# A change to a kernel

A Trainium2 kernel in Tile. Each change is traced through the code before it is run; then its result is given, and at the end why.

## The inputs

The reference program's inputs, by name, type and shape:

~~~text
L0_attn_x: float32 [8, 512, 128]
L0_attn_Wqkv: float32 [384, 128]
L0_attn_Wo: float32 [128, 128]
L0_ffn_Wqkv: float32 [6, 128, 3072]
L0_ffn_q_scale: float32 [6, 64]
L0_ffn_k_scale: float32 [6, 64]
L0_ffn_Wo: float32 [6, 1024, 128]
L0_ffn_ln_g: float32 [6, 128]
L0_ffn_ln_b: float32 [6, 128]
L0_ffn_W1: float32 [6, 128, 682]
L0_ffn_b1: float32 [6, 682]
L0_ffn_W2: float32 [6, 341, 128]
L0_ffn_b2: float32 [6, 128]
~~~

## The kernel

This version passes the check below.

~~~python
import math
from contextlib import ExitStack
import concourse.bass as bass
import concourse.tile as tile
from concourse import mybir
from concourse._compat import with_exitstack
from concourse.masks import make_identity
F32 = mybir.dt.float32
BF16 = mybir.dt.bfloat16
AF = mybir.ActivationFunctionType
ALU = mybir.AluOpType
AX = mybir.AxisListType
PSUM = bass.MemoryType.PSUM
P = 128
N = 512
NT = N // P
D = 128
H = 16
Q = 32
DH = D // H
NUM_ITER = 4
STJ_EPS = 1e-6
FAR = 1e18
DHL = 64
INNER = H * DHL
NPAIR = H // 2
WIN = 32
QB = 64
KB = QB + WIN
NQ = N // QB
HH = H // 2
HC = HH * DHL
NEG = -1e30
QK_SCALE = 8.0
LNSC = 2.0**20
DI = int(D * 4 * 2 / 3)
CH = [(c, min(P, DI - c)) for c in range(0, DI, P)]
NCH = len(CH)
@with_exitstack
def tile_kernel(
    ctx: ExitStack,
    tc: tile.TileContext,
    x: bass.AP,
    a_wqkv: bass.AP,
    a_wo: bass.AP,
    f_wqkv: bass.AP,
    f_qs: bass.AP,
    f_ks: bass.AP,
    f_wo: bass.AP,
    f_g: bass.AP,
    f_b: bass.AP,
    f_w1: bass.AP,
    f_b1: bass.AP,
    f_w2: bass.AP,
    f_b2: bass.AP,
    rot: bass.AP,
    out: bass.AP,
):
    nc = tc.nc
    NB = x.shape[0]
    DEPTH = f_wqkv.shape[0]
    const = ctx.enter_context(tc.tile_pool(name="const", bufs=1))
    ident = const.tile([P, P], F32, name="ident")
    make_identity(nc, ident)
    ident_h = const.tile([P, P], BF16, name="ident_h")
    nc.gpsimd.tensor_copy(ident_h, ident)
    eps_ln = const.tile([P, 1], F32, name="eps_ln")
    nc.gpsimd.memset(eps_ln, 1e-5)
    dram = ctx.enter_context(tc.tile_pool(name="dram", bufs=1, space=bass.MemoryType.DRAM))
    x2 = [dram.tile([N, D], F32, name=f"x2{b}") for b in range(NB)]
    xT = const.tile([P, NB, N], F32, name="xT")
    nc.scalar.preload_act_table_set("natural_log_exp_and_others")
    def normalized_T(pool, ppool, xb, dst):
        st = pool.tile([P, NT, 6], F32, name="st")
        mv = pool.tile([P, NT, 2], F32, name="mv")
        for c in range(NT):
            nc.vector.bn_stats(st[:, c, :], xb[:, c, :])
            nc.vector.bn_aggr(mv[:, c, :], st[:, c, :])
        rstd = pool.tile([P, NT], F32, name="rstd")
        nc.scalar.activation(rstd, mv[:, :, 1], AF.Ln, bias=eps_ln)
        nc.scalar.activation(rstd, rstd, AF.Exp, scale=-0.5)
        xn = pool.tile([P, NT, D], F32, name="xn", bufs=1)
        pt = ppool.tile([P, N], F32, name="pt", tag="misc")
        for c in range(NT):
            nc.vector.tensor_scalar(
                xn[:, c, :], xb[:, c, :], mv[:, c, 0:1], rstd[:, c : c + 1],
                ALU.subtract, ALU.mult,
            )
            nc.tensor.transpose(pt[:, c * P : (c + 1) * P], xn[:, c, :], ident)
        nc.scalar.copy(dst, pt)
    with ExitStack() as c1:
        k1 = c1.enter_context(tc.tile_pool(name="k1", bufs=1))
        bt = c1.enter_context(tc.tile_pool(name="bt", bufs=2))
        sp = c1.enter_context(tc.tile_pool(name="sp", bufs=1))
        dp = c1.enter_context(tc.tile_pool(name="dp", bufs=2))
        tr = c1.enter_context(tc.tile_pool(name="tr", bufs=2))
        sm = c1.enter_context(tc.tile_pool(name="sm", bufs=4))
        ps_s = c1.enter_context(tc.tile_pool(name="ps_s", bufs=4, space=PSUM))
        ps_t = c1.enter_context(tc.tile_pool(name="ps_t", bufs=2, space=PSUM))
        ps_m = c1.enter_context(tc.tile_pool(name="ps_m", bufs=1, space=PSUM))
        ps_o = c1.enter_context(tc.tile_pool(name="ps_o", bufs=1, space=PSUM))
        jmask = k1.tile([P, 4], F32, name="jmask")
        nc.gpsimd.memset(jmask, 1.0 / math.sqrt(DH))
        jm4 = k1.tile([P, 4, 4], F32, name="jm4")
        nc.gpsimd.memset(jm4, 0.0)
        for g in range(4):
            for j in range(4):
                nc.gpsimd.affine_select(
                    out=jm4[:, g, j : j + 1], in_=jmask[:, j : j + 1],
                    pattern=[[0, 1]], base=-(32 * g + 8 * j), channel_multiplier=1,
                    compare_op=ALU.is_ge, fill=0.0,
                )
                nc.gpsimd.affine_select(
                    out=jm4[:, g, j : j + 1], in_=jm4[:, g, j : j + 1],
                    pattern=[[0, 1]], base=32 * g + 8 * j + 7, channel_multiplier=-1,
                    compare_op=ALU.is_ge, fill=0.0,
                )
        nc.vector.tensor_reduce(
            jmask, jm4.rearrange("p g j -> p j g"), axis=AX.X, op=ALU.max
        )
        tri = k1.tile([P, Q], F32, name="tri")
        nc.gpsimd.memset(tri, 1.0)
        for g in range(3, -1, -1):
            for cols, fill in ((-1, 0.0), (0, 1.0))[: 2 if g else 1]:
                nc.gpsimd.affine_select(
                    out=tri, in_=tri, pattern=[[cols, Q]], base=-Q * g, channel_multiplier=1,
                    compare_op=ALU.is_ge, fill=fill,
                )
        far = k1.tile([P, N], F32, name="far")
        nc.gpsimd.memset(far, 0.0)
        nc.vector.tensor_scalar(far[:, N - Q : N], tri, 1.0, -FAR, ALU.subtract, ALU.mult)
        w_in = tr.tile([P, 4, D], F32, name="w_in", tag="dT")
        nc.sync.dma_start(w_in[:, 0:3, :], a_wqkv.rearrange("(c p) d -> p c d", p=P))
        nc.sync.dma_start(w_in[:, 3, :], a_wo)
        wT = k1.tile([P, 4, D], F32, name="wT")
        pw = ps_m.tile([P, N], F32, name="pw", tag="misc")
        for c in range(4):
            nc.tensor.transpose(pw[:, c * P : (c + 1) * P], w_in[:, c, :], ident)
        nc.scalar.copy(wT.rearrange("p c d -> p (c d)"), pw)
        xs = []
        def load_x():
            if len(xs) < NB:
                xb = bt.tile([P, NT, D], F32, name="xb", bufs=3)
                nc.sync.dma_start(xb, x[len(xs)].rearrange("(c p) d -> p c d", p=P))
                xs.append(xb)
        load_x()
        def project(b):
            load_x()
            xnT = bt.tile([P, N], F32, name="xnT", bufs=1)
            normalized_T(bt, ps_m, xs[b], xnT)
            qj = bt.tile([P, 4, N], F32, name="qj", bufs=1)
            pq = ps_m.tile([P, N], F32, name="pq", tag="misc")
            nc.tensor.matmul(pq, lhsT=wT[:, 0, :], rhs=xnT, start=True, stop=True)
            for j in range(4):
                nc.vector.tensor_scalar(
                    qj[:, j, :], pq, jmask[:, j : j + 1], None, ALU.mult
                )
            kn = bt.tile([P, N], F32, name="kn", bufs=1)
            pk = ps_m.tile([P, N], F32, name="pk", tag="misc")
            nc.tensor.matmul(pk, lhsT=wT[:, 1, :], rhs=xnT, start=True, stop=True)
            nc.scalar.activation(kn, pk, AF.Copy, scale=-1.0)
            va = bt.tile([P, NT, H, 32], F32, name="va")
            nc.gpsimd.memset(va[:, :, :, DH : DH + 1], 1.0)
            nc.gpsimd.memset(va[:, :, :, DH + 1 : 32], 0.0)
            pv = ps_m.tile([P, N], F32, name="pv", tag="misc")
            for c in range(NT):
                nc.tensor.matmul(
                    pv[:, c * P : (c + 1) * P], lhsT=xnT[:, c * P : (c + 1) * P],
                    rhs=wT[:, 2, :], start=True, stop=True,
                )
            nc.vector.tensor_copy(
                va[:, :, :, 0:DH], pv.rearrange("p (c h d) -> p c h d", c=NT, h=H)
            )
            return qj, kn, va
        def keys(W, a):
            return W - Q * (3 - a)
        def pieces(d, W):
            at = [sum(keys(W, c) for c in range(a)) for a in range(5)]
            return [d[:, at[a] : at[a + 1]] for a in range(4)]
        def block(b, rb, proj):
            W = (rb + 1) * P
            return dict(
                b=b, x=xs[b], rb=rb, W=W, proj=proj, ns=[None] * 4, nkb=rb + 1,
                dl=sm.tile([P, H], F32, name="dl"), o4=None,
            )
        def scores(t, j):
            rb, W, (qj, kn, va) = t["rb"], t["W"], t["proj"]
            ns = t["ns"][j] = sp.tile([P, 4 * W - 6 * Q], F32, name="ns", tag=f"ns{rb}{j}")
            nv = pieces(ns, W)
            mn = sm.tile([P, 4], F32, name="mn")
            s = [ps_s.tile([P, W], F32, name="s", tag="s") for a in range(4)]
            for a in range(4):
                q0 = rb * P + a * Q
                for g in range(4):
                    rows = slice(32 * g, 32 * g + 32)
                    nc.tensor.matmul(
                        s[a][rows, 0 : keys(W, a)], lhsT=qj[rows, j, q0 : q0 + Q],
                        rhs=kn[rows, 0 : keys(W, a)], start=True, stop=True,
                    )
            for a in range(4):
                nc.vector.tensor_tensor_reduce(
                    nv[a], s[a][:, 0 : keys(W, a)], far[:, N - keys(W, a) : N],
                    1.0, 3e38, ALU.add, ALU.min, mn[:, a : a + 1],
                )
            lam = sm.tile([P, 4], F32, name="lam")
            nc.vector.tensor_scalar(lam, mn, -1.0, 1.0, ALU.mult, ALU.add)
            for a in range(4):
                nc.vector.tensor_scalar(
                    nv[a], nv[a], lam[:, a : a + 1], STJ_EPS, ALU.add, ALU.max
                )
        def add_growth(t, d, j):
            W = t["W"]
            for a, (o, n) in enumerate(zip(pieces(d, W), pieces(t["ns"][j], W))):
                by = t["dl"][:, 4 * j + a : 4 * j + a + 1]
                nc.gpsimd.tensor_tensor(o, n, by.to_broadcast([P, keys(W, a)]), ALU.add)
        def newton(t, k):
            W, dl = t["W"], t["dl"]
            st = sm.tile([P, H, 2, 3], F32, name="stw")
            for j in range(4):
                ns = t["ns"][j]
                few = W <= 2 * P
                d = dp.tile([P, 4 * W - 6 * Q], F32, name="d", tag="df" if few else "d")
                dv, nv = pieces(d, W), pieces(ns, W)
                if k == 0:
                    nc.scalar.activation(d, ns, AF.Ln)
                elif few:
                    add_growth(t, d, j)
                    nc.scalar.activation(d, d, AF.Ln)
                else:
                    for a in range(4):
                        c = 4 * j + a
                        nc.scalar.activation(dv[a], nv[a], AF.Ln, bias=dl[:, c : c + 1])
                nc.scalar.activation(d, d, AF.Exp, scale=-1.0)
                for a in range(4):
                    nc.vector.bn_stats(st[:, 4 * j + a].rearrange("p u k -> p (u k)"), dv[a])
            mean = st[:, :, :, 1]
            s1 = sm.tile([P, H, 2], F32, name="s1")
            nc.vector.tensor_tensor(s1, mean, st[:, :, :, 0], ALU.mult)
            q2 = sm.tile([P, H, 2], F32, name="q2")
            nc.vector.tensor_tensor(q2, s1, mean, ALU.mult)
            nc.vector.tensor_tensor(q2, q2, st[:, :, :, 2], ALU.add)
            sw2 = sm.tile([P, H], F32, name="sw2")
            nc.vector.tensor_tensor(sw2, q2[:, :, 0], q2[:, :, 1], ALU.add)
            sw = sm.tile([P, H], F32, name="sw")
            nc.vector.scalar_tensor_tensor(
                sw, s1[:, :, 0], -1.0, s1[:, :, 1], ALU.add, ALU.add
            )
            nc.vector.reciprocal(sw2, sw2)
            nc.vector.tensor_tensor(sw, sw, sw2, ALU.mult)
            if k > 0:
                nc.vector.tensor_tensor(sw, sw, dl, ALU.add)
            nc.vector.tensor_scalar(dl, sw, 0.0, None, ALU.max)
        def attend_add(t, j):
            d = t["d"] = dp.tile([P, 4 * t["W"] - 6 * Q], F32, name="da", tag="da", bufs=3)
            if t["W"] <= 2 * P:
                add_growth(t, d, j)
        def attend_weigh(t, j):
            W, d = t["W"], t["d"]
            if W <= 2 * P:
                nc.scalar.activation(d, d, AF.Ln)
            else:
                for a, (o, n) in enumerate(zip(pieces(d, W), pieces(t["ns"][j], W))):
                    c = 4 * j + a
                    nc.scalar.activation(o, n, AF.Ln, bias=t["dl"][:, c : c + 1])
            nc.scalar.activation(d, d, AF.Exp, scale=-1.0)
            for v in pieces(d, W):
                diag = v[:, v.shape[1] - Q :]
                nc.gpsimd.tensor_tensor(diag, diag, tri, ALU.mult)
        def attend_sum(t, d, j):
            nkb, W, (qj, kn, va) = t["nkb"], t["W"], t["proj"]
            if j == 0:
                t["o4"] = bt.tile([P, 4, P], F32, name="o4")
            dT = tr.tile([P, nkb, 4, P], F32, name="dT", tag="dT")
            for a in range(4):
                d0 = sum(keys(W, c) for c in range(a))
                pt = ps_t.tile([P, nkb, P], F32, name="dTp", tag="t")
                for kb in range(nkb):
                    nc.tensor.transpose(
                        pt[:, kb, :], d[:, d0 + kb * P : d0 + (kb + 1) * P], ident
                    )
                nc.vector.tensor_copy(dT[:, :, a, :], pt)
            po = ps_o.tile([P, 4, Q], F32, name="po")
            for kb in range(nkb - 1):
                for g in range(4):
                    rows = slice(32 * g, 32 * g + 32)
                    nc.tensor.matmul(
                        po[rows, :, :], lhsT=va[:, kb, 4 * g + j, :],
                        rhs=dT[:, kb, :, rows], start=(kb == 0), stop=False,
                    )
            for a in range(4):
                seen = Q * (a + 1)
                for g in range(4):
                    rows = slice(32 * g, 32 * g + 32)
                    nc.tensor.matmul(
                        po[rows, a, :], lhsT=va[0:seen, nkb - 1, 4 * g + j, :],
                        rhs=dT[0:seen, nkb - 1, a, rows],
                        start=(nkb == 1), stop=(nkb == 1 or a == 3),
                    )
            nc.vector.tensor_copy(t["o4"][:, j, :], po.rearrange("p a q -> p (a q)"))
            if j == 3:
                attend_end(t)
                if t["rb"] == 1:
                    b, xb = t["b"], t["x"]
                    normalized_T(bt, ps_m, xb, xT[:, b, :])
                    nc.sync.dma_start(x2[b].rearrange("(c p) d -> p c d", p=P), xb)
        def attend_end(t):
            xb, rb, o4 = t["x"], t["rb"], t["o4"]
            pq = ps_m.tile([P, 4, 4, 32], F32, name="pq4", tag="misc")
            for j in range(4):
                nc.tensor.transpose(pq[:, j].rearrange("p g r -> p (g r)"), o4[:, j, :], ident)
            den = sm.tile([P, 4, 4], F32, name="den")
            nc.vector.reciprocal(den, pq[:, :, :, DH])
            o = bt.tile([P, H, DH], F32, name="o")
            nc.vector.tensor_tensor(
                o.rearrange("p (g j) d -> p j g d", j=4), pq[:, :, :, 0:DH],
                den.unsqueeze(3).to_broadcast([P, 4, 4, DH]), ALU.mult,
            )
            pT = ps_m.tile([P, P], F32, name="pT", tag="misc")
            nc.tensor.transpose(pT, o.rearrange("p h d -> p (h d)"), ident)
            oT = bt.tile([P, P], F32, name="oT")
            nc.scalar.copy(oT, pT)
            pr = ps_m.tile([P, P], F32, name="pr", tag="misc")
            nc.tensor.matmul(pr, lhsT=oT, rhs=wT[:, 3, :], start=True, stop=True)
            nc.vector.tensor_tensor(xb[:, rb, :], xb[:, rb, :], pr, ALU.add)
        work = [(b, rbs) for b in range(NB) for rbs in ((3, 0), (2, 1))]
        proj = project(0)
        nxt = [block(0, rb, proj) for rb in work[0][1]]
        for j in range(4):
            for t in nxt:
                scores(t, j)
        now, before, ready = [], [], None
        for w in range(len(work) + 1):
            before, now, nxt = now, nxt, []
            if w + 1 < len(work):
                b, rbs = work[w + 1]
                nxt = [block(b, rb, proj) for rb in rbs]
            for k in range(NUM_ITER):
                for u in range(2):
                    if before:
                        attend_add(before[u], k)
                    if nxt:
                        scores(nxt[u], k)
                    if now:
                        newton(now[u], k)
                    if ready:
                        attend_sum(*ready)
                        ready = None
                    if before:
                        attend_weigh(before[u], k)
                        ready = (before[u], before[u]["d"], k)
            if w + 2 < len(work) and work[w + 2][1][0] == 3:
                if ready:
                    attend_sum(*ready)
                    ready = None
                proj = project(work[w + 2][0])
        attend_sum(*ready)
    k2 = ctx.enter_context(tc.tile_pool(name="k2", bufs=1))
    wp = ctx.enter_context(tc.tile_pool(name="wp", bufs=1))
    wf = ctx.enter_context(tc.tile_pool(name="wf", bufs=2))
    vp = ctx.enter_context(tc.tile_pool(name="vp", bufs=2))
    qp = ctx.enter_context(tc.tile_pool(name="qp", bufs=2))
    tp = ctx.enter_context(tc.tile_pool(name="tp", bufs=2))
    ps_a = ctx.enter_context(tc.tile_pool(name="ps_a", bufs=4, space=PSUM))
    ps_b = ctx.enter_context(tc.tile_pool(name="ps_b", bufs=2, space=PSUM))
    ps_c = ctx.enter_context(tc.tile_pool(name="ps_c", bufs=1, space=PSUM))
    gate = k2.tile([P, NCH, N], F32, name="gate")
    nc.gpsimd.memset(gate[:, NCH - 1], 0.0)
    band = k2.tile([P, NT, KB], BF16, name="band")
    nc.gpsimd.memset(band, 0.0)
    for u in range(2):
        rows_u = band[u * QB : (u + 1) * QB]
        nc.gpsimd.affine_select(
            out=rows_u, in_=rows_u, pattern=[[0, NT], [1, KB]], base=0,
            channel_multiplier=-1, compare_op=ALU.is_ge, fill=NEG,
        )
        nc.gpsimd.affine_select(
            out=rows_u, in_=rows_u, pattern=[[0, NT], [-1, KB]], base=WIN,
            channel_multiplier=1, compare_op=ALU.is_ge, fill=NEG,
        )
    nc.gpsimd.memset(band[0:QB, 0, 0:WIN], NEG)
    rot_sb = k2.tile([P, 4, NT, DHL], F32, name="rot_sb")
    nc.sync.dma_start(rot_sb, rot.rearrange("t (c p) e -> p t c e", p=P))
    hd = DHL // 2
    qks = k2.tile([P, 4, DEPTH, DHL], F32, name="qks")
    for k, src in enumerate((f_qs, f_ks)):
        nc.sync.dma_start(qks[:, 2 * k], src.partition_broadcast(P))
        for u in range(2):
            nc.sync.dma_start(
                qks[:, 2 * k + 1, :, u * hd : (u + 1) * hd],
                src[:, (1 - u) * hd : (2 - u) * hd].partition_broadcast(P),
            )
    NV = 3 + 2 * NCH
    rows = tp.tile([DEPTH, NV, P], F32, name="rows", tag="prT")
    nc.vector.memset(rows, 0.0)
    for k, src in enumerate((f_g, f_b, f_b2)):
        nc.sync.dma_start(rows[:, k, :], src)
    for u in range(2):
        for k, (c0, cn) in enumerate(CH):
            nc.sync.dma_start(
                rows[:, 3 + u * NCH + k, 0:cn], f_b1[:, u * DI + c0 : u * DI + c0 + cn]
            )
    vec = k2.tile([P, NV, DEPTH], F32, name="vec")
    pvec = ps_a.tile([P, NV, DEPTH], F32, name="pvec", tag="mm")
    for k in range(NV):
        nc.tensor.transpose(pvec[:, k, :], rows[:, k, :], ident[:DEPTH, :DEPTH])
    nc.vector.tensor_copy(vec, pvec)
    def load_qkv(l, hv):
        w = wp.tile([P, 3, HC], F32, name="wqkv", tag=f"wqkv{hv}")
        for k in range(3):
            c0 = k * INNER + hv * HC
            nc.sync.dma_start(w[:, k, :], f_wqkv[l][:, c0 : c0 + HC])
        return w
    def load_wo(l, hv):
        wo = wp.tile([P, NPAIR // 2, D], F32, name="wo", tag=f"wo{hv}")
        nc.sync.dma_start(wo, f_wo[l][hv * HC : (hv + 1) * HC, :].rearrange("(c p) d -> p c d", p=P))
        return wo
    def tables(l):
        tab = wp.tile([P, 4, NT, DHL], F32, name="tab", bufs=2)
        root = math.sqrt(LNSC)
        for k in range(4):
            nc.vector.scalar_tensor_tensor(
                tab[:, k], rot_sb[:, k], root * QK_SCALE if k < 2 else root,
                qks[:, k, l, :].unsqueeze(1).to_broadcast([P, NT, DHL]), ALU.mult, ALU.mult,
            )
        return tab
    def load_ffn_weights(l):
        w1 = wf.tile([P, 2 * DI], F32, name="w1")
        nc.sync.dma_start(w1, f_w1[l])
        w2 = wf.tile([P, NCH, D], F32, name="w2")
        for k, (c0, cn) in enumerate(CH):
            nc.sync.dma_start(w2[:cn, k, :], f_w2[l][c0 : c0 + cn, :])
        return w1, w2
    def shifted(b, name):
        xs = tp.tile([P, N], F32, name=name)
        hf = D // 2
        nc.gpsimd.tensor_copy(xs[0:hf, :], xT[0:hf, b, :])
        nc.gpsimd.memset(xs[hf:D, 0:1], 0.0)
        nc.gpsimd.tensor_copy(xs[hf:D, 1:N], xT[hf:D, b, 0 : N - 1])
        return xs
    def begin(l, b, hv, xs):
        qn = [qp.tile([P, NT, HH, DHL], F32, name=f"qn{t}") for t in range(2)]
        v = vp.tile([P, NT, HC], F32, name="v", bufs=1)
        v3 = vp.tile([KB, NQ, HC], F32, name="v3")
        return dict(l=l, b=b, hv=hv, xs=xs, qn=qn, v=v, v3=v3)
    def prepare_qk(g, wqkv, tab, c):
        xs = g["xs"]
        lhsT = xs[:, c * P : (c + 1) * P]
        ss = tp.tile([P, 2, HH], F32, name="ss", bufs=3)
        for t in range(2):
            m = ps_a.tile([P, HH, DHL], F32, name="m", tag="mm")
            nc.tensor.matmul(
                m.rearrange("p h e -> p (h e)"), lhsT=lhsT, rhs=wqkv[:, t, :],
                start=True, stop=True,
            )
            sq = tp.tile([P, HH, DHL], F32, name="sq")
            nc.scalar.activation(sq, m, AF.Square)
            nc.vector.tensor_reduce(ss[:, t, :], sq, axis=AX.X, op=ALU.add)
            qc = g["qn"][t][:, c]
            nc.vector.tensor_tensor(
                qc, m, tab[:, 2 * t, c, :].unsqueeze(1).to_broadcast([P, HH, DHL]), ALU.mult
            )
            qr = tp.tile([P, HH, 2, hd], F32, name="qr")
            mh = m.rearrange("p h (u e) -> p h u e", u=2)
            for u in range(2):
                sw = tab[:, 2 * t + 1, c, u * hd : (u + 1) * hd]
                nc.vector.tensor_tensor(
                    qr[:, :, u, :], mh[:, :, 1 - u, :],
                    sw.unsqueeze(1).to_broadcast([P, HH, hd]), ALU.mult,
                )
            nc.gpsimd.tensor_tensor(qc, qc, qr.rearrange("p h u e -> p h (u e)"), ALU.add)
        gelus()
        nc.vector.tensor_scalar(ss, ss, 1e-24, None, ALU.max)
        nc.scalar.activation(ss, ss, AF.Ln, scale=LNSC)
        nc.scalar.activation(ss, ss, AF.Exp, scale=-0.5)
        for t in range(2):
            qc = g["qn"][t][:, c]
            nc.gpsimd.tensor_tensor(
                qc, qc, ss[:, t, :].unsqueeze(2).to_broadcast([P, HH, DHL]), ALU.mult
            )
    def prepare_v(g, wqkv, c):
        xs, v = g["xs"], g["v"]
        lhsT = xs[:, c * P : (c + 1) * P]
        pv = ps_a.tile([P, HC], F32, name="pv2", tag="mm")
        nc.tensor.matmul(
            pv, lhsT=lhsT, rhs=wqkv[:, 2, :],
            start=True, stop=True,
        )
        nc.scalar.copy(v[:, c, :], pv)
    def spread(g):
        v, v3 = g["v"], g["v3"]
        nc.gpsimd.memset(v3[0:WIN, 0, :], 0.0)
        for u in range(2):
            nc.sync.dma_start(v3[WIN:KB, u::2, :], v[u * QB : (u + 1) * QB])
        nc.sync.dma_start(v3[0:WIN, 1::2, :], v[QB - WIN : QB])
        nc.sync.dma_start(v3[0:WIN, 2::2, :], v[P - WIN : P, 0 : NT - 1])
    def turn(a):
        g, p = a["g"], a["p"]
        a["qT"] = qT = []
        for t in range(2):
            pt = ps_a.tile([P, N], F32, name="ptq", tag="mm")
            for c in range(NT):
                nc.tensor.transpose(
                    pt[:, c * P : (c + 1) * P],
                    g["qn"][t][:, c, 2 * p : 2 * p + 2, :].rearrange("p h e -> p (h e)"), ident,
                )
            q = tp.tile([P, N], F32, name=f"qT{t}")
            nc.scalar.copy(q, pt)
            qT.append(q)
    def weigh(a):
        qT = a["qT"]
        a["pr"] = pr = tp.tile([P, 2, NT, KB], F32, name="pr", bufs=3)
        nm = tp.tile([P, 2, NT], F32, name="nm")
        s = [ps_b.tile([P, NT, KB], F32, name="s2") for e in range(2)]
        for e in range(2):
            nc.tensor.matmul(
                s[e].rearrange("p c k -> p (c k)"), lhsT=ident_h,
                rhs=band.rearrange("p c k -> p (c k)"), start=True, stop=False,
            )
        for n in range(NQ):
            c, u = n // 2, n % 2
            k0 = max(n * QB - WIN, 0)
            for e in range(2):
                hr = slice(e * DHL, (e + 1) * DHL)
                nc.tensor.matmul(
                    s[e][u * QB : (u + 1) * QB, c, KB - (n + 1) * QB + k0 : KB],
                    lhsT=qT[0][hr, n * QB : (n + 1) * QB], rhs=qT[1][hr, k0 : (n + 1) * QB],
                    start=False, stop=(n >= NQ - 2),
                )
        for e in range(2):
            nc.vector.tensor_reduce(nm[:, e], s[e], axis=AX.X, op=ALU.max, negate=True)
            nc.vector.tensor_tensor(
                pr[:, e], s[e], nm[:, e].unsqueeze(2).to_broadcast([P, NT, KB]), ALU.add
            )
        flat = pr.rearrange("p e c k -> p (e c) k")
        nc.scalar.activation(flat, flat, AF.Exp)
    def share(a):
        flat = a["pr"].rearrange("p e c k -> p (e c) k")
        rs = tp.tile([P, 2 * NT], F32, name="rs")
        nc.vector.tensor_reduce(rs, flat, axis=AX.X, op=ALU.add)
        nc.vector.reciprocal(rs, rs)
        nc.gpsimd.tensor_tensor(
            flat, flat, rs.unsqueeze(2).to_broadcast([P, 2 * NT, KB]), ALU.mult
        )
    def turn_weights(a):
        pr = a["pr"]
        a["prT"] = prT = tp.tile([KB, 2, NT, P], F32, name="prT")
        for e in range(2):
            pT = ps_a.tile([KB, NT, P], F32, name="pT2", tag="mm")
            for c in range(NT):
                nc.tensor.transpose(pT[:, c, :], pr[:, e, c, :], ident)
            nc.scalar.copy(prT[:, e], pT)
    def gather(a):
        g, p, prT = a["g"], a["p"], a["prT"]
        po = ps_c.tile([P, N], F32, name="po2")
        for n in range(NQ):
            for e in range(2):
                h = 2 * p + e
                nc.tensor.matmul(
                    po[e * DHL : (e + 1) * DHL, n * QB : (n + 1) * QB],
                    lhsT=g["v3"][:, n, h * DHL : (h + 1) * DHL],
                    rhs=prT[:, e, n // 2, (n % 2) * QB : (n % 2 + 1) * QB],
                    start=True, stop=True,
                )
        a["oT"] = oT = tp.tile([P, N], F32, name="oT2")
        nc.scalar.copy(oT, po)
    def leave(a, wo, acc):
        g, p, oT = a["g"], a["p"], a["oT"]
        pp = g["hv"] * (NPAIR // 2) + p
        nc.tensor.matmul(
            acc, lhsT=wo[:, p, :], rhs=oT, start=(pp == 0), stop=(pp == NPAIR - 1)
        )
    waiting = []
    def gelus():
        if waiting:
            flat = waiting.pop().rearrange("p k n -> p (k n)")
            tc.no_sync_barrier()
            nc.scalar.activation(flat, flat, AF.Gelu)
            nc.scalar.preload_act_table_set("natural_log_exp_and_others")
            tc.no_sync_barrier()
    def feed_forward(b, l, w1, w2):
        xs = shifted(b, "xf")
        yield
        px = ps_a.tile([P, NT, D], F32, name="px", tag="mm")
        for c in range(NT):
            nc.tensor.transpose(px[:, c, :], xs[:, c * P : (c + 1) * P], ident)
        xt = tp.tile([P, NT, D], F32, name="xt", bufs=1)
        nc.scalar.copy(xt, px)
        st = tp.tile([P, NT, 6], F32, name="st")
        mv = tp.tile([P, NT, 2], F32, name="mv")
        for c in range(NT):
            nc.vector.bn_stats(st[:, c, :], xt[:, c, :])
            nc.vector.bn_aggr(mv[:, c, :], st[:, c, :])
        yield
        rn = tp.tile([P, NT], F32, name="rn")
        nc.scalar.activation(rn, mv[:, :, 1], AF.Ln, bias=eps_ln)
        nc.scalar.activation(rn, rn, AF.Exp, scale=-0.5)
        for c in range(NT):
            nc.vector.tensor_scalar(
                xt[:, c, :], xt[:, c, :], mv[:, c, 0:1], rn[:, c : c + 1],
                ALU.subtract, ALU.mult,
            )
        yield
        pn = ps_a.tile([P, N], F32, name="pn", tag="mm")
        for c in range(NT):
            nc.tensor.transpose(pn[:, c * P : (c + 1) * P], xt[:, c, :], ident)
        xn = tp.tile([P, N], F32, name="xn_ffn", bufs=1)
        nc.scalar.activation(
            xn, pn, AF.Identity, bias=vec[:, 1, l : l + 1], scale=vec[:, 0, l : l + 1]
        )
        yield
        for k, (c0, cn) in enumerate(CH):
            gp = ps_a.tile([P, N], F32, name="gp", tag="mm")
            nc.tensor.matmul(
                gp[:cn], lhsT=w1[:, DI + c0 : DI + c0 + cn], rhs=xn, start=True, stop=True
            )
            nc.vector.tensor_scalar(
                gate[:cn, k], gp[:cn], vec[:cn, 3 + NCH + k, l : l + 1], None, ALU.add
            )
        waiting.append(gate)
        yield
        for k, (c0, cn) in enumerate(CH):
            ap = ps_a.tile([P, N], F32, name="ap", tag="mm")
            nc.tensor.matmul(
                ap[:cn], lhsT=w1[:, c0 : c0 + cn], rhs=xn, start=True, stop=True
            )
            nc.vector.scalar_tensor_tensor(
                gate[:cn, k], ap[:cn], vec[:cn, 3 + k, l : l + 1], gate[:cn, k],
                ALU.add, ALU.mult,
            )
        tc.no_sync_barrier()
        yield
        y = ps_a.tile([P, N], F32, name="y2", tag="mm")
        for k, (c0, cn) in enumerate(CH):
            nc.tensor.matmul(
                y, lhsT=w2[:cn, k, :], rhs=gate[:cn, k], start=(k == 0), stop=(k == NCH - 1)
            )
        nc.vector.scalar_tensor_tensor(
            xT[:, b, :], y, vec[:, 2, l : l + 1], xT[:, b, :], ALU.add, ALU.add
        )
        if l == DEPTH - 1:
            xr = tp.tile([P, NT, D], F32, name="xr")
            nc.sync.dma_start(xr, x2[b].rearrange("(c p) d -> p c d", p=P))
            yield
            pf = ps_a.tile([P, NT, D], F32, name="pf", tag="mm")
            for c in range(NT):
                nc.tensor.transpose(pf[:, c, :], xT[:, b, c * P : (c + 1) * P], ident)
            nc.vector.tensor_tensor(xr, xr, pf, ALU.add)
            nc.sync.dma_start(out[b].rearrange("(c p) d -> p c d", p=P), xr)
    LAG = 2
    PH = NPAIR // 2
    halves = [(l, b, hv) for l in range(DEPTH) for b in range(NB) for hv in range(2)]
    wq = {hv: load_qkv(0, hv) for hv in range(2)}
    wo = {hv: load_wo(0, hv) for hv in range(2)}
    tab = {0: tables(0)}
    w12 = {0: load_ffn_weights(0)}
    groups = []
    def open_half(i):
        l, b, hv = halves[i]
        groups.append(begin(l, b, hv, shifted(b, "xs") if hv == 0 else groups[-1]["xs"]))
    def prepared(g):
        l, b, hv = g["l"], g["b"], g["hv"]
        spread(g)
        if l + 1 < DEPTH:
            if b == NB - 1:
                wq[hv] = load_qkv(l + 1, hv)
            if b == NB - 2 and hv == 0:
                tab[l + 1] = tables(l + 1)
                w12[l + 1] = load_ffn_weights(l + 1)
    open_half(0)
    for c in range(NT):
        prepare_qk(groups[0], wq[0], tab[0], c)
        prepare_v(groups[0], wq[0], c)
    prepared(groups[0])
    pairs, parts, acc = [], [], None
    t = -1
    while t < len(halves) * PH + LAG or parts:
        i, p = t // PH, t % PH
        a = done = ahead = None
        if 0 <= i < len(halves):
            a = dict(g=groups[i], p=p)
            pairs.append(a)
        if LAG <= t < len(pairs) + LAG:
            done = pairs[t - LAG]
        if a:
            turn(a)
        if 1 <= t < len(pairs) + 1:
            share(pairs[t - 1])
        if done:
            turn_weights(done)
        i, c = (t + 1) // PH + 1, (t + 1) % PH
        if i < len(halves):
            if c == 0:
                open_half(i)
            ahead = groups[i]
            prepare_qk(ahead, wq[ahead["hv"]], tab[ahead["l"]], c)
        gelus()
        if a:
            weigh(a)
        if done:
            gather(done)
        if ahead:
            prepare_v(ahead, wq[ahead["hv"]], c)
            if c == PH - 1:
                prepared(ahead)
        parts = [n for n in parts if next(n, n) is not n]
        if done:
            l, b, hv = (done["g"][n] for n in ("l", "b", "hv"))
            if done["p"] == 0 and hv == 0:
                acc = ps_c.tile([P, N], F32, name="acc")
            leave(done, wo[hv], acc)
            if done["p"] == PH - 1:
                if b == NB - 1 and l + 1 < DEPTH:
                    wo[hv] = load_wo(l + 1, hv)
                if hv == 1:
                    nc.vector.tensor_tensor(xT[:, b, :], xT[:, b, :], acc, ALU.add)
                    parts.append(feed_forward(b, l, *w12[l]))
        t += 1
def rotary():
    import numpy as np
    f = np.float32
    half = np.arange(0, DHL, 2, dtype=f)
    inv_freq = (f(1.0) / np.power(f(10000.0), half / f(DHL))).astype(f)
    t = np.arange(N, dtype=f)
    freqs = t[:, None] * inv_freq[None, :]
    base = ((half + f(0.4 * DHL)) / f(1.4 * DHL)).astype(f)
    scale = np.power(base[None, :], ((t - f(N // 2)) / f(WIN // 2))[:, None]).astype(f)
    cos, sin = np.cos(freqs).astype(f), np.sin(freqs).astype(f)
    tabs = []
    for sc in (scale, f(1.0) / scale):
        tabs += [np.tile(cos * sc, (1, 2)), np.concatenate([-sin * sc, sin * sc], 1)]
    return np.ascontiguousarray(np.stack(tabs).astype(f))
_INS = [
    "L0_attn_x", "L0_attn_Wqkv", "L0_attn_Wo", "L0_ffn_Wqkv", "L0_ffn_q_scale",
    "L0_ffn_k_scale", "L0_ffn_Wo", "L0_ffn_ln_g", "L0_ffn_ln_b", "L0_ffn_W1",
    "L0_ffn_b1", "L0_ffn_W2", "L0_ffn_b2",
]
def kernel(**inputs):
    import numpy as _np
    import concourse.bacc as _bacc
    import concourse.tile as _tile
    from concourse import mybir as _mybir
    from concourse.bass_utils import run_bass_kernel_spmd as _run
    nc = _bacc.Bacc("TRN2", target_bir_lowering=False, num_devices=1)
    arrays, args = {}, []
    for name in _INS + ["rotary"]:
        a = rotary() if name == "rotary" else _np.ascontiguousarray(inputs[name])
        arrays[f"in_{name}_dram"] = a
        args.append(
            nc.dram_tensor(
                f"in_{name}_dram", a.shape, _mybir.dt.from_np(a.dtype), kind="ExternalInput"
            ).ap()
        )
    shape = inputs["L0_attn_x"].shape
    args.append(nc.dram_tensor("out_0_dram", shape, F32, kind="ExternalOutput").ap())
    with _tile.TileContext(nc) as tc:
        tile_kernel(tc, *args)
    r = _run(nc, [arrays], core_ids=[0])
    return r.results[0]["out_0_dram"]
~~~

## The check

Each version is built for the chip and then run in the instruction-level simulator with its race detector on. The run must end, and the outputs must be finite and agree with the reference within bounds. A version can fail by a data race, a semaphore race, a deadlock, NaN or inf, wrong values, a read of memory that it has not written, or a refusal by the build. The simulator fills memory that was never written with NaN and refuses most reads of bytes that still belong to an earlier tile. Tile gives a tile its slot at its first write; tiles of one tag take their slots in the order in which the code first writes them, while other ready work may be reordered; a deadlock over slots is found when the kernel is built. The race detector takes semaphore waits and drains, with what follows from them, as order. Queue order serves between TensorE's matmuls and transposes, except in the row-tile case below; on another engine it does not order a compute instruction's write after an earlier compute instruction's read, whatever the distance. It also counts as data races, when nothing orders them, two engines on one PSUM bank and 32-partition quadrant, reads included; two matmuls from different row tiles of one tiling mode into one bank and quadrant; and two Pool instructions in which different Q7 cores both read or both write the same 16 partitions, the cores being counted from each operand's start partition. A wait on an engine's compute instruction covers its earlier compute instructions. Most reads of SBUF or PSUM bytes last written under another tensor's name are refused, padding included.

## Change 1, to the kernel above

~~~diff
--- before.py
+++ after.py
@@ -25,9 +25,10 @@
 INNER = H * DHL
 NPAIR = H // 2
 WIN = 32
-QB = 64
+QB = 32
 KB = QB + WIN
 NQ = N // QB
+UB = P // QB
 HH = H // 2
 HC = HH * DHL
 NEG = -1e30
@@ -365,19 +366,19 @@
     ps_c = ctx.enter_context(tc.tile_pool(name="ps_c", bufs=1, space=PSUM))
     gate = k2.tile([P, NCH, N], F32, name="gate")
     nc.gpsimd.memset(gate[:, NCH - 1], 0.0)
-    band = k2.tile([P, NT, KB], BF16, name="band")
+    band = k2.tile([P, 2, NT, KB], BF16, name="band")
     nc.gpsimd.memset(band, 0.0)
-    for u in range(2):
+    for u in range(UB):
         rows_u = band[u * QB : (u + 1) * QB]
         nc.gpsimd.affine_select(
-            out=rows_u, in_=rows_u, pattern=[[0, NT], [1, KB]], base=0,
+            out=rows_u, in_=rows_u, pattern=[[0, 2], [0, NT], [1, KB]], base=0,
             channel_multiplier=-1, compare_op=ALU.is_ge, fill=NEG,
         )
         nc.gpsimd.affine_select(
-            out=rows_u, in_=rows_u, pattern=[[0, NT], [-1, KB]], base=WIN,
+            out=rows_u, in_=rows_u, pattern=[[0, 2], [0, NT], [-1, KB]], base=WIN,
             channel_multiplier=1, compare_op=ALU.is_ge, fill=NEG,
         )
-    nc.gpsimd.memset(band[0:QB, 0, 0:WIN], NEG)
+    nc.gpsimd.memset(band[0:QB, :, 0, 0:WIN], NEG)
     rot_sb = k2.tile([P, 4, NT, DHL], F32, name="rot_sb")
     nc.sync.dma_start(rot_sb, rot.rearrange("t (c p) e -> p t c e", p=P))
     hd = DHL // 2
@@ -440,7 +441,7 @@
     def begin(l, b, hv, xs):
         qn = [qp.tile([P, NT, HH, DHL], F32, name=f"qn{t}") for t in range(2)]
         v = vp.tile([P, NT, HC], F32, name="v", bufs=1)
-        v3 = vp.tile([KB, NQ, HC], F32, name="v3")
+        v3 = vp.tile([P, NQ // 2, HC], F32, name="v3")
         return dict(l=l, b=b, hv=hv, xs=xs, qn=qn, v=v, v3=v3)
     def prepare_qk(g, wqkv, tab, c):
         xs = g["xs"]
@@ -489,10 +490,15 @@
     def spread(g):
         v, v3 = g["v"], g["v3"]
         nc.gpsimd.memset(v3[0:WIN, 0, :], 0.0)
-        for u in range(2):
-            nc.sync.dma_start(v3[WIN:KB, u::2, :], v[u * QB : (u + 1) * QB])
-        nc.sync.dma_start(v3[0:WIN, 1::2, :], v[QB - WIN : QB])
-        nc.sync.dma_start(v3[0:WIN, 2::2, :], v[P - WIN : P, 0 : NT - 1])
+        for u in range(UB):
+            for w in range(2):
+                own = v[u * QB : (u + 1) * QB, w::2]
+                nc.sync.dma_start(v3[w * KB + WIN : (w + 1) * KB, u::UB, :], own)
+                at = slice(w * KB, w * KB + WIN)
+                if u < UB - 1:
+                    nc.sync.dma_start(v3[at, u + 1 :: UB, :], own)
+        nc.sync.dma_start(v3[KB : KB + WIN, 0::UB, :], v[P - WIN : P, 0::2])
+        nc.sync.dma_start(v3[0:WIN, UB, :], v[P - WIN : P, 1])
     def turn(a):
         g, p = a["g"], a["p"]
         a["qT"] = qT = []
@@ -510,27 +516,25 @@
         qT = a["qT"]
         a["pr"] = pr = tp.tile([P, 2, NT, KB], F32, name="pr", bufs=3)
         nm = tp.tile([P, 2, NT], F32, name="nm")
-        s = [ps_b.tile([P, NT, KB], F32, name="s2") for e in range(2)]
-        for e in range(2):
-            nc.tensor.matmul(
-                s[e].rearrange("p c k -> p (c k)"), lhsT=ident_h,
-                rhs=band.rearrange("p c k -> p (c k)"), start=True, stop=False,
-            )
+        s = ps_b.tile([P, 2, NT, KB], F32, name="s2")
+        nc.tensor.matmul(
+            s.rearrange("p e c k -> p (e c k)"), lhsT=ident_h,
+            rhs=band.rearrange("p e c k -> p (e c k)"), start=True, stop=False,
+        )
         for n in range(NQ):
-            c, u = n // 2, n % 2
+            c, u = n // UB, n % UB
             k0 = max(n * QB - WIN, 0)
             for e in range(2):
                 hr = slice(e * DHL, (e + 1) * DHL)
                 nc.tensor.matmul(
-                    s[e][u * QB : (u + 1) * QB, c, KB - (n + 1) * QB + k0 : KB],
+                    s[u * QB : (u + 1) * QB, e, c, KB - (n + 1) * QB + k0 : KB],
                     lhsT=qT[0][hr, n * QB : (n + 1) * QB], rhs=qT[1][hr, k0 : (n + 1) * QB],
-                    start=False, stop=(n >= NQ - 2),
-                )
-        for e in range(2):
-            nc.vector.tensor_reduce(nm[:, e], s[e], axis=AX.X, op=ALU.max, negate=True)
-            nc.vector.tensor_tensor(
-                pr[:, e], s[e], nm[:, e].unsqueeze(2).to_broadcast([P, NT, KB]), ALU.add
-            )
+                    start=False, stop=(n >= NQ - UB and e == 1),
+                )
+        nc.vector.tensor_reduce(nm, s, axis=AX.X, op=ALU.max, negate=True)
+        nc.vector.tensor_tensor(
+            pr, s, nm.unsqueeze(3).to_broadcast([P, 2, NT, KB]), ALU.add
+        )
         flat = pr.rearrange("p e c k -> p (e c) k")
         nc.scalar.activation(flat, flat, AF.Exp)
     def share(a):
@@ -543,22 +547,27 @@
         )
     def turn_weights(a):
         pr = a["pr"]
-        a["prT"] = prT = tp.tile([KB, 2, NT, P], F32, name="prT")
+        a["prT"] = prT = tp.tile([P, 2, NT // 2, P], F32, name="prT")
+        pT = ps_a.tile([P, 2, NT // 2, P], F32, name="pT2", tag="mm")
         for e in range(2):
-            pT = ps_a.tile([KB, NT, P], F32, name="pT2", tag="mm")
-            for c in range(NT):
-                nc.tensor.transpose(pT[:, c, :], pr[:, e, c, :], ident)
-            nc.scalar.copy(prT[:, e], pT)
+            for c in range(NT // 2):
+                nc.tensor.transpose(
+                    pT[:, e, c, :], pr[:, e, 2 * c : 2 * c + 2, :].rearrange("p c k -> p (c k)"),
+                    ident,
+                )
+        nc.scalar.copy(prT, pT)
     def gather(a):
         g, p, prT = a["g"], a["p"], a["prT"]
         po = ps_c.tile([P, N], F32, name="po2")
         for n in range(NQ):
+            c, u = n // UB, n % UB
+            kr = slice((c % 2) * KB, (c % 2 + 1) * KB)
             for e in range(2):
                 h = 2 * p + e
                 nc.tensor.matmul(
                     po[e * DHL : (e + 1) * DHL, n * QB : (n + 1) * QB],
-                    lhsT=g["v3"][:, n, h * DHL : (h + 1) * DHL],
-                    rhs=prT[:, e, n // 2, (n % 2) * QB : (n % 2 + 1) * QB],
+                    lhsT=g["v3"][kr, (c // 2) * UB + u, h * DHL : (h + 1) * DHL],
+                    rhs=prT[kr, e, c // 2, u * QB : (u + 1) * QB],
                     start=True, stop=True,
                 )
         a["oT"] = oT = tp.tile([P, N], F32, name="oT2")
~~~

### Trace

1. The diff, hunk by hunk.
- Constants: `QB` goes 64 to 32, so `KB` = 64, `NQ` = 16, `UB` = 4.
- `band`: bf16 [128, 2, 4, 64]; selects run over four 32-partition slices with a 3-dim pattern; the NEG memset covers both e.
- `begin`: `v3` becomes [128, 8, 512] f32, pool `vp`, 2 slots.
- `spread`: new DMAs from `v` into `v3`.
- `weigh`: one PSUM tile `s` [128, 2, 4, 64] replaces two tiles of tag `s2`; one mask matmul, one reduce, one add.
- `turn_weights`: one `pT` [128, 2, 2, 128] of tag `mm`, four transposes, one copy; `prT` [128, 2, 2, 128].
- `gather`: operands are taken from partitions `kr` of `v3` and `prT`; the output `po` is unchanged in shape.

2. Space. `v3` is 8·512·4 = 16 KiB per partition before and after. `pr` falls from 768 to 512 floats, `prT` from 1024 to 512. `band` grows from 768 to 1024 bytes. In PSUM, `s` is 2·4·64 = 512 fp32, exactly one 2 KiB bank, and `pT` is 512 fp32, one bank. The bank count stays 4 (`ps_a`) + 2 (`ps_b`) + 2 (`po2`, `acc`) = 8. The mask matmul has 512 output columns, the limit of one bank. Space is not exceeded.

3. The mask. For slice u, the channel counts from the slice start, as for u = 1 in the old loop. The first select keeps k − i ≥ 0, the second 32 − k + i ≥ 0. Query i of block n sees key position 32n − 32 + k, so kept keys run from the query minus 32 to the query itself, the same window as with QB = 64. `band[0:QB, :, 0, 0:WIN]` masks the keys before position 0 for n = 0. The Pool slices now start at partitions 0, 32, 64, 96. Do two Pool instructions with different cores touch the same 16 partitions? The full memset (start 0) precedes a select on partitions 32–63, which is a read after write on one tile; Tile tracks that dependency, and whether it places a wait between two Pool instructions is not in the printed lines. The four slices are disjoint from each other. No finding rests on this place.

4. Coverage of `v3`. `gather` reads block n = 4c + u at partitions (c%2)·64 onward, slot (c//2)·4 + u. So w = c%2 and slot = (c//2)·4 + u.
- Own keys: `v[u*QB:(u+1)*QB, w::2]` holds chunks c = w, w+2 and goes to partitions w·64+32..w·64+63, slots u and u+4. With u = 0..3 and w = 0, 1 all eight slots are written in both halves.
- Previous keys for u+1 = 1, 2, 3: slots `u + 1 :: UB` are {1,5}, {2,6}, {3,7}, two each, matching the two chunks of `own`.
- u = 0, w = 1 (c = 1, 3): partitions 64–95, slots 0 and 4, from `v[96:128, 0::2]`, chunks 0 and 2. Correct.
- u = 0, w = 0: slot 4 (c = 2) from `v[96:128, 1]`; slot 0 (c = 0) from the memset of zero.
Every byte that `gather` reads is written under the name `v3`, and no two writes overlap.

5. Indices in `weigh`. n = 0: c = 0, u = 0, k0 = 0, columns 64 − 32 + 0 = 32..63, rhs keys 0..31. n = 1: u = 1, k0 = 0, columns 64 − 64 + 0 = 0..63, keys 0..63. n = 6: c = 1, u = 2, k0 = 160, columns 64 − 224 + 160 = 0..63, keys 160..223. n = 15: c = 3, u = 3, k0 = 448, keys 448..511. The mask matmul with `start=True` writes all 128 partitions and 512 columns and sets the bits; each score matmul adds once onto its own region. `stop` is set at n = 12..15 with e = 1, the last write of each quadrant. The values line up.

6. Row tiles in `weigh`. `hr = slice(e * DHL, (e + 1) * DHL)` gives operands `qT[0][hr, ...]` and `qT[1][hr, ...]` starting at partition 0 for e = 0 and at partition 64 for e = 1, each 64 rows deep. The Trainium skill, "TensorE: Matmul & The Clock Gate", states that the row position of a tile follows from where the operands start in SBUF, so e = 0 and e = 1 are different row tiles, both 64 rows by 32 columns. Where do they write? Formerly to `s[e]`, two tiles and two banks. Now both write `s[u*QB:(u+1)*QB, e, c, ...]`. For n = 0: e = 0 writes partitions 0–31, fp32 columns 32..63; e = 1 writes partitions 0–31, columns 256+32..256+63. Same bank, same quadrant 0, issued back to back. The Trainium skill, "PSUM — Partial Sum Buffer", states that different row tiles may not access one bank at the same time, that software must synchronise them, and that disjoint columns do not avoid a collision. Does anything order the pair? The bytes are disjoint, so no data dependency exists. Tile gives two TensorE instructions queue order only, which the check does not accept across row tiles. The loop contains no barrier, and both matmuls wait on the same `qT` copies, produced before either. The pair is unordered, and it repeats for every n up to 15, in quadrant n%4.

7. `turn_weights`. The input `pr[:, e, 2c:2c+2, :]` is 128 contiguous floats per partition, so each transpose is a full 128×128. Output partition (c%2)·64 + k, column = query partition u·32 + i, which is what `prT[kr, e, c // 2, u*QB:(u+1)*QB]` reads. All four use the whole array and none accumulates; `nc.scalar.copy(prT, pT)` is the only reader of the bank. This hunk is sound.

8. Row tiles in `gather`. `kr` is 0..63 for n = 0–3 and 8–11, and 64..127 for n = 4–7 and 12–15; both operands start at the same partition. `po` is one bank of 512 fp32. At n = 3, e = 0 row tile 0 writes partitions 0–63, columns 96..127; at n = 4, e = 0 row tile 64 writes partitions 0–63, columns 128..159. These are again different row tiles of one 64×64 mode in one bank and the same quadrants, with no wait between. Formerly every operand started at partition 0. This is a second conflict of the same kind.

9. Vector operands. The reduce and the add each take one PSUM input `s`, [128, 2, 4, 64], partition plus three free dims, the same rank as the broadcast in `attend_end`. `nm` is written by the reduce before the add reads it, a tracked dependency. `share` sees the same flat view with KB = 64.

10. Weighing. Space, coverage and indexing hold, so neither a refusal nor wrong values nor an unwritten read is expected. Two bank conflicts across row tiles are present on every schedule. The first `weigh` runs at t = 0, and the first `gather` at t = 2 because `LAG` = 2, so the conflict in `s` between e = 0 and e = 1 at n = 0 is met first. The forecast is a data race reported on the PSUM bank of `s2`.

Verdict before the run: it fails with a data race (chance of passing: 4 in 100).

### Result

The version failed with a data race.

~~~text
PsumBankConflict: PSUM bank conflict (core 0): PE WRITE(s2_19295) and the earlier PE WRITE(s2_19295) both use PSUM bank 4, partitions 0-31, and nothing orders them: the earlier instruction is PE instruction #6491 and engine PE is only synchronized with PE instructions through #6488. PSUM collision: two Tensor Engine matmuls from different row tiles (stationary operands at SBUF partitions 0 and 64, tiling mode 64x32) write the same PSUM bank quadrant (partitions 0-31 and 0-31) without ordering. The PE array runs different row tiles of one tiling mode concurrently; on trn2 this is NRT error 1004 (PSUM_COLLISION) at 4 or more fp32 columns per matmul and silently wrong sums at 1-2 columns.
Prior Instruction I-19297 :  PE Matmult out=[dt.float32@s2_19295_set+32:[[512, 32], [1, 32]]] in=[dt.float32@qT1_19265_set:[[512, 64], [1, 32]], dt.float32@qT0_19258_set:[[512, 64], [1, 32]]] start_tensor_calc=False stop_tensor_calc=False tile_size=(64, 32) tile_position=(0, 0) 
Current Instruction I-19298 :  PE Matmult out=[dt.float32@s2_19295_set+288:[[512, 32], [1, 32]]] in=[dt.float32@qT1_19265_set+32768:[[512, 64], [1, 32]], dt.float32@qT0_19258_set+32768:[[512, 64], [1, 32]]] start_tensor_calc=False stop_tensor_calc=False tile_size=(64, 32) tile_position=(64, 0) 
~~~

## Trying a fix

Step 6 found it: I-19297 (e = 0, tile_position (0, 0), `s2`+32) and I-19298 (e = 1, (64, 0), +288) share bank 4, partitions 0-31. Each row tile needs its own bank; step 8's `po` needs the same by chunk parity, with eight banks kept.

~~~diff
--- before.py
+++ after.py
@@ -517,9 +517,10 @@
         a["pr"] = pr = tp.tile([P, 2, NT, KB], F32, name="pr", bufs=3)
         nm = tp.tile([P, 2, NT], F32, name="nm")
-        s = ps_b.tile([P, 2, NT, KB], F32, name="s2")
-        nc.tensor.matmul(
-            s.rearrange("p e c k -> p (e c k)"), lhsT=ident_h,
-            rhs=band.rearrange("p e c k -> p (e c k)"), start=True, stop=False,
-        )
+        s = [ps_b.tile([P, NT, KB], F32, name="s2") for e in range(2)]
+        for e in range(2):
+            nc.tensor.matmul(
+                s[e].rearrange("p c k -> p (c k)"), lhsT=ident_h,
+                rhs=band[:, e].rearrange("p c k -> p (c k)"), start=True, stop=False,
+            )
         for n in range(NQ):
             c, u = n // UB, n % UB
@@ -528,12 +529,13 @@
                 hr = slice(e * DHL, (e + 1) * DHL)
                 nc.tensor.matmul(
-                    s[u * QB : (u + 1) * QB, e, c, KB - (n + 1) * QB + k0 : KB],
+                    s[e][u * QB : (u + 1) * QB, c, KB - (n + 1) * QB + k0 : KB],
                     lhsT=qT[0][hr, n * QB : (n + 1) * QB], rhs=qT[1][hr, k0 : (n + 1) * QB],
-                    start=False, stop=(n >= NQ - UB and e == 1),
-                )
-        nc.vector.tensor_reduce(nm, s, axis=AX.X, op=ALU.max, negate=True)
-        nc.vector.tensor_tensor(
-            pr, s, nm.unsqueeze(3).to_broadcast([P, 2, NT, KB]), ALU.add
-        )
+                    start=False, stop=(n >= NQ - UB),
+                )
+        for e in range(2):
+            nc.vector.tensor_reduce(nm[:, e], s[e], axis=AX.X, op=ALU.max, negate=True)
+            nc.vector.tensor_tensor(
+                pr[:, e], s[e], nm[:, e].unsqueeze(2).to_broadcast([P, NT, KB]), ALU.add
+            )
         flat = pr.rearrange("p e c k -> p (e c) k")
         nc.scalar.activation(flat, flat, AF.Exp)
@@ -559,5 +561,8 @@
     def gather(a):
         g, p, prT = a["g"], a["p"], a["prT"]
-        po = ps_c.tile([P, N], F32, name="po2")
+        po = [
+            ps_c.tile([P, NT // 2, P], F32, name="po2"),
+            ps_a.tile([P, NT // 2, P], F32, name="po3", tag="mm"),
+        ]
         for n in range(NQ):
             c, u = n // UB, n % UB
@@ -566,5 +571,5 @@
                 h = 2 * p + e
                 nc.tensor.matmul(
-                    po[e * DHL : (e + 1) * DHL, n * QB : (n + 1) * QB],
+                    po[c % 2][e * DHL : (e + 1) * DHL, c // 2, u * QB : (u + 1) * QB],
                     lhsT=g["v3"][kr, (c // 2) * UB + u, h * DHL : (h + 1) * DHL],
                     rhs=prT[kr, e, c // 2, u * QB : (u + 1) * QB],
@@ -572,5 +577,7 @@
                 )
         a["oT"] = oT = tp.tile([P, N], F32, name="oT2")
-        nc.scalar.copy(oT, po)
+        halves_T = oT.rearrange("p (c r q) -> p r c q", r=2, q=P)
+        for r in range(2):
+            nc.scalar.copy(halves_T[:, r], po[r])
     def leave(a, wo, acc):
         g, p, oT = a["g"], a["p"], a["oT"]
~~~

Of the 64-row matmuls, each bank now receives one row tile: `s[e]` by head, `po[c % 2]` by chunk parity. A slot's next tenant waits for the copy or add that read it. PSUM stays at 4 + 2 + 2 = 8 banks, since `po3` borrows an `mm` slot whose release needs no later tile. The hidden risk is the sixteen DMAs of `spread`, which the stopped run may not have fully exercised. A pass is likelier than not. Chance of passing: 80 in 100.

The patched version passed the check.

The pass confirms that separate banks end the reported conflict and that the whole agrees with the reference; the patched version was not run on a chip. It cures the fault. "Each row tile needs its own bank" is too strong: a wait would also serve, and the check accepts different row tiles in separate quadrants of one bank, as in `scores`. Given up are, among others, the single mask matmul, reduce and add in `weigh`, the single copy in `gather`, and an `mm` slot while `gather` uses it. `band` keeps two equal copies, of which one would do. The `gather` hunk was not tested alone.

## Why change 1 failed

Row tiles of one tiling mode that are unordered may not share a bank and quadrant, even at disjoint columns; the message and the Trainium skill, "PSUM — Partial Sum Buffer", agree. The original kernel had the same `hr`, protected by `s[e]` being two tiles in two banks.

A run on a chip would be harmed where the pair overlaps: 32 columns exceed the four from which the message gives error 1004.

The trace in hindsight. Step 6 decided it, naming the pair that the run reported. Step 3 left open whether Tile places a wait between Pool instructions; the four slices remain in the patched version, so the check accepts them, which settles nothing about the chip. The second conflict, of step 8, was never reported, since the failure came in `weigh`; the patched version removes it by giving each chunk parity its own bank. The layouts of steps 4 and 7 stay in the patched version, and its agreement with the reference bears their coverage and index claims out.

To carry over. When a change packs matmul outputs into one PSUM tile, or slices matmul operands by partition, list for each matmul its operand start partition, bank and output quadrants. Different row tiles of one tiling mode must not share a bank and quadrant without a wait or an explicit drain between them, even at disjoint columns.
